# A change to a kernel

A Trainium2 kernel in Tile for eight cores. Each change is traced through the code before it is run; then its result is given, and at the end why.

## The inputs

From the reference program:

~~~python
kernel_name = 'mk_sandwich_d1_jaxref_r4_9164ea'
~~~

The reference program's inputs, by name, type and shape, before any split over the cores:

~~~text
L0_attn_x: bfloat16 [8, 512, 512]
L0_attn_w_qkv: bfloat16 [512, 1536]
L0_attn_w_o: bfloat16 [512, 512]
L0_ffn_ln1_w: bfloat16 [512]
L0_ffn_ln2_w: bfloat16 [512]
L0_ffn_kv_d_w: bfloat16 [512, 128]
L0_ffn_q_d_w: bfloat16 [512, 128]
L0_ffn_k_u_w: bfloat16 [128, 256]
L0_ffn_v_u_w: bfloat16 [128, 512]
L0_ffn_q_u_w: bfloat16 [128, 256]
L0_ffn_rope_k_w: bfloat16 [512, 256]
L0_ffn_rope_q_w: bfloat16 [128, 256]
L0_ffn_o_w: bfloat16 [512, 512]
L0_ffn_sh_gate: bfloat16 [512, 256]
L0_ffn_sh_up: bfloat16 [512, 256]
L0_ffn_sh_down: bfloat16 [256, 512]
L0_ffn_r_gate: bfloat16 [7, 512, 256]
L0_ffn_r_up: bfloat16 [7, 512, 256]
L0_ffn_r_down: bfloat16 [7, 256, 512]
L0_ffn_router_w: bfloat16 [512, 7]
L0_ffn_router_b: bfloat16 [7]
~~~

## The kernel

This version passes the check below. Parts that the changes do not touch are left out, as marked.

~~~python
import numpy as np
import ml_dtypes
import concourse.bass as bass
from concourse import mybir
from concourse.libnrt import PhysicalAddress, get_dma_mask_from_physical, logical_to_physical_core_id
AF = mybir.ActivationFunctionType
ALU = mybir.AluOpType
BF = mybir.dt.bfloat16
F32 = mybir.dt.float32
NB = 4
NH = 16
LAT_PE, LAT = 215.0, 130.0
SUM_LO, SUM_HI = 2.0 ** -80, 2.0 ** 80
LIMITS = {"g": 3, "s": 4, "gu": 2, "y": 2}
RESERVE = {"g": 1, "gu": 1, "y": 1}
BIAS = {"DVE": 300.0}
WINDOW = 40.0
STAGE = {
    "ln1": (344, 437, 345, 362),
    "qk": (196, -174, 124, 1310),
    "v": (258, 866, 157, -234),
    "a1": (-2127, 39, 1011, 37),
    "wo": (890, 595, 594, 860),
    "lat": (-62, 859, 452, 400),
    "a2": (-2197, 260, 83, -2198),
    "wo2": (845, 29, 341, 380),
    "rt": (-140, 195, 252, 250),
    "x1": (251, 1309, 261, 195),
    "side": (1727, 1327, 775, 438),
    "moe": (441, 889, 1212, 1503),
}
class Buf:
    def __init__(self, make, cls=None):
        self.make, self.cls, self.tile, self.slot = make, cls, None, None
        self.writers, self.readers, self.left = [], [], 0
    @property
    def t(self):
        if self.tile is None:
            self.tile = self.make()
        return self.tile
    def __getitem__(self, k):
        return self.t[k]
class Sched:
    def __init__(self, limits):
        self.ops, self.limits = [], limits
    def op(self, eng, dur, reads, writes, fn, prio=0.0):
        if not isinstance(eng, (list, tuple)):
            eng, dur, fn = [eng], [dur], [fn]
        i = len(self.ops)
        preds = set()
        for b in reads:
            preds.update(b.writers)
        for b in writes:
            preds.update(b.readers)
        for b in set(reads) | set(writes):
            b.left += 1
        for b in reads:
            b.readers.append(i)
        for b in writes:
            b.writers.append(i)
        preds.discard(i)
        self.ops.append((eng, dur, preds, list({*reads, *writes}), fn, prio))
        return i
    def run(self):
# ... lines 65 to 67 left out
        npred = [len(o[2]) for o in ops]
        for i, o in enumerate(ops):
            for p in o[2]:
                succ[p].append(i)
# ... lines 72 to 77 left out
        while avail:
            cands = []
            res = dict(RESERVE, s=4 if any(b.cls == "s" and b.slot is None for i in avail for b in ops[i][3]) else 0)
            for i in avail:
                eng, dur, preds, bufs, fn, prio = ops[i]
                est = ready_t[i]
                ok, need = True, {}
                for b in bufs:
                    if b.cls is not None and b.slot is None:
                        need[b.cls] = need.get(b.cls, 0) + 1
                for c, k in need.items():
                    sl = slots.get(c, [])
                    if c in used:
                        if c in ("gu", "y"):
                            held = sum(max(used[d], res[d]) for d in used if d != c)
                        else:
                            held = sum(used.values()) - used[c]
                        sl = banks if used[c] + k <= self.limits[c] and held + used[c] + k <= 8 else []
                    if len(sl) < k:
                        ok = False
# ... lines 98 to 112 left out
            for b in bufs:
                if b.cls is not None and b.slot is None:
                    sl = banks if b.cls in used else slots[b.cls]
                    sl.remove(min(sl))
                    b.slot = True
                    if b.cls in used:
                        used[b.cls] += 1
                b.left -= 1
                if b.left == 0 and b.cls is not None:
                    (banks if b.cls in used else slots[b.cls]).append(end + LAT)
                    if b.cls in used:
                        used[b.cls] -= 1
            for j in succ[i]:
                pe = ops[j][0][0] == "PE"
                lat = 2000.0 if eng == "SP" else 0.0 if (eng == "PE" and pe) else LAT_PE if eng == "PE" or pe else LAT
                ready_t[j] = max(ready_t[j], end + lat)
                npred[j] -= 1
# ... lines 130 to 136 left out
class Direct:
    def __init__(self):
        self.limits = {}
    def op(self, eng, dur, reads, writes, fn, prio=0.0):
        (fn[0] if isinstance(fn, list) else fn)()
def input_shard_spec():
    return {"L0_attn_x": (("core_a", "core_b", "hbm"), None, None)}
def _tables():
    bf = ml_dtypes.bfloat16
    ident = np.eye(128, dtype=np.float32)
    t = np.arange(512, dtype=np.float32)
    def tab(hd):
        inv = (1.0 / 10000.0 ** (np.arange(0, hd, 2, dtype=np.float32) / hd)).astype(np.float32)
        ang = np.outer(inv, t).astype(np.float32)
        return np.cos(ang), np.sin(ang)
    c, s = tab(32)
    cos1 = np.tile(np.concatenate([c, c], 0), (4, 1))
    sin1 = np.tile(np.concatenate([s, s], 0), (4, 1))
    c, s = tab(16)
    one, zero = np.ones((16, 512), np.float32), np.zeros((16, 512), np.float32)
    cos2 = np.tile(np.concatenate([one, c, c], 0), (4, 1))
    sin2 = np.tile(np.concatenate([zero, s, s], 0), (4, 1))
    p1 = np.zeros((128, 128), np.float32)
    p2 = np.zeros((128, 128), np.float32)
    for h in range(4):
        b = 32 * h
        for i in range(16):
            p1[b + 16 + i, b + i] = -1.0
            p1[b + i, b + 16 + i] = 1.0
        for i in range(8):
            p2[b + 24 + i, b + 16 + i] = -1.0
            p2[b + 16 + i, b + 24 + i] = 1.0
    e = np.zeros((4, 128, 128), np.float32)
    for j in range(8):
        odd, r, c0 = j // 4, 16 * j, 32 * (j % 4) + 16
        for i in range(16):
            e[odd, r + i, c0 + i] = 1.0
        for i in range(8):
            e[2 + odd, r + 8 + i, c0 + i] = -1.0
            e[2 + odd, r + i, c0 + 8 + i] = 1.0
    cosu, sinu = np.tile(np.concatenate([c, c], 0), (8, 1)), np.tile(np.concatenate([s, s], 0), (8, 1))
    small = np.concatenate([ident, p1, p2, *e], 1).astype(bf)
    big = np.concatenate([cos1, sin1, cos2, sin2, cosu, sinu], 1).astype(bf)
    return small, big
def kernel(tc, ins, outs):
    nc = tc.nc
    V, A, G, PE = nc.vector, nc.scalar, nc.gpsimd, nc.tensor
    x_in = ins["L0_attn_x"][0]
    EPS = 1e-5
    SC = float(1.0 / np.sqrt(32.0))
    small_np, big_np = _tables()
    small_d = nc.inline_tensor(small_np, name="c_small")
    big_d = nc.inline_tensor(big_np, name="c_big")
    out = outs[0]
    with (
        tc.sbuf_pool(name="w", bufs=1) as wp,
        tc.sbuf_pool(name="act", bufs=2) as ap,
        tc.sbuf_pool(name="pp", bufs=6) as ppool,
        tc.sbuf_pool(name="al", bufs=1) as al,
        tc.psum_pool(name="ps", bufs=1) as ps,
    ):
        S = Sched(dict(LIMITS))
        def keep(t):
            b = Buf(None)
            b.tile = t
            return b
        def load(dst, src, bytes_, buf, dst_tile=None):
            S.op("SP", max(385.0, bytes_ / 330.0), [], [buf], lambda: nc.sync.dma_start(out=dst, in_=src), -1000.0)
        x_t = [wp.tile([128, 512], BF, name=f"x{b}") for b in range(NB)]
        small = wp.tile([128, 896], BF, name="small")
        big = al.tile([128, 4, 512], BF, name="big", offset=16384)
        wqkv = [al.tile([128, 4, 512], BF, name=f"wqkv{i}", offset=4096 * i) for i in range(3)]
        wo1 = al.tile([128, 4, 512], BF, name="wo1", offset=20480)
        lnw = wp.tile([128, 2, 4], BF, name="lnw")
        wlat_r = al.tile([128, 4, 256], BF, name="wlat_r", offset=12288)
        wrk_r = al.tile([128, 4, 256], BF, name="wrk_r", offset=14336)
        wku_r = wp.tile([128, 3, 256], BF, name="wku_r")
        wvu = wp.tile([128, 512], BF, name="wvu")
        wo2 = al.tile([128, 4, 512], BF, name="wo2", offset=24576)
        wrt = wp.tile([128, 4, 7], BF, name="wrt")
        rbb = wp.tile([128, 7], BF, name="rbb")
        wgu = [wp.tile([128, 4, 512], BF, name=f"wgu{e}") for e in range(8)]
        wdn = [wp.tile([128, 2, 512], BF, name=f"wdn{e}") for e in range(8)]
        mhalf = wp.tile([128, 2], F32, name="mhalf")
        iota8 = wp.tile([128, 8], F32, name="iota8")
        lnwf = wp.tile([128, 2, 4], F32, name="lnwf")
        vaug = [[wp.tile([128, NH, 33], BF, name=f"vaug{a}_{b}") for b in range(NB)] for a in range(2)]
        wlat = wp.tile([128, 4, 256], BF, name="wlat")
        wrk = al.tile([128, 4, 256], BF, name="wrk", offset=28672)
        tabu = al.tile([128, 2, 512], BF, name="tabu", offset=30720)
        wku = wp.tile([128, NH, 32], BF, name="wku")
        wq2 = wp.tile([128, NH, 32], BF, name="wq2")
        ident, P1, P2 = small[:, 0:128], small[:, 128:256], small[:, 256:384]
        spread = lambda i: small[:, 384 + 128 * i:512 + 128 * i]
        X = [keep(t) for t in x_t]
        SMALL, SMALL2, TAB = keep(small), keep(small), [keep(big), keep(big), keep(tabu)]
        WQKV = [keep(t) for t in wqkv]
        WO1, WO2, WVU, WRT, RBB, LNW = keep(wo1), keep(wo2), keep(wvu), keep(wrt), keep(rbb), keep(lnw)
        WLATR, WRKR, WKUR = keep(wlat_r), keep(wrk_r), [keep(wku_r) for _ in range(3)]
        WLAT, WRK, WKU, WQ2 = keep(wlat), keep(wrk), keep(wku), keep(wq2)
        WGU, WDN = [keep(t) for t in wgu], [keep(t) for t in wdn]
        MHALF, IOTA, LNWF = keep(mhalf), keep(iota8), keep(lnwf)
        VA = [[keep(vaug[a][b]) for b in range(NB)] for a in range(2)]
        K1 = 1024
        wq_v = ins["L0_attn_w_qkv"].rearrange("(k p) c -> p k c", p=128)
        rows = lambda n: ins["L0_ffn_" + n].rearrange("(k p) c -> p k c", p=128)
        load(x_t[0][:], x_in[0:128, :], 128 * K1, X[0])
        load(small[:, 0:256], small_d[:, 0:256], 64 * K1, SMALL)
        load(wqkv[0][:], wq_v[:, :, 0:512], 512 * K1, WQKV[0])
        load(x_t[1][:], x_in[128:256, :], 128 * K1, X[1])
        load(big[:, 0:2, :], big_d[:, 0:1024].rearrange("p (a t) -> p a t", a=2), 256 * K1, TAB[0])
        load(wqkv[1][:], wq_v[:, :, 512:1024], 512 * K1, WQKV[1])
        load(x_t[2][:], x_in[256:384, :], 128 * K1, X[2])
        load(wqkv[2][:], wq_v[:, :, 1024:1536], 512 * K1, WQKV[2])
        load(x_t[3][:], x_in[384:512, :], 128 * K1, X[3])
        load(wo1[:], ins["L0_attn_w_o"].rearrange("(k p) c -> p k c", p=128), 512 * K1, WO1)
        load(lnw[:, 0, :], ins["L0_ffn_ln1_w"].rearrange("(k p) -> p k", p=128), 1, LNW)
        load(lnw[:, 1, :], ins["L0_ffn_ln2_w"].rearrange("(k p) -> p k", p=128), 1, LNW)
        load(wlat_r[:, :, 0:128], rows("kv_d_w"), 128 * K1, WLATR)
        load(wlat_r[:, :, 128:256], rows("q_d_w"), 128 * K1, WLATR)
        load(wrk_r[:], rows("rope_k_w"), 256 * K1, WRKR)
        load(small[:, 256:896], small_d[:, 256:896], 160 * K1, SMALL2)
        load(tabu[:], big_d[:, 2048:3072].rearrange("p (a t) -> p a t", a=2), 256 * K1, TAB[2])
        for i, n in enumerate(("k_u_w", "q_u_w", "rope_q_w")):
            load(wku_r[:, i, :], ins["L0_ffn_" + n][:, :], 64 * K1, WKUR[i])
        load(big[:, 2:4, :], big_d[:, 1024:2048].rearrange("p (a t) -> p a t", a=2), 256 * K1, TAB[1])
        load(wvu[:], ins["L0_ffn_v_u_w"][:, :], 128 * K1, WVU)
        load(wo2[:], rows("o_w"), 512 * K1, WO2)
        load(wrt[:], rows("router_w"), 8 * K1, WRT)
        load(rbb[:], ins["L0_ffn_router_b"][:].partition_broadcast(128), 1, RBB)
        for e in range(8):
            gs, us, ds_ = ((ins["L0_ffn_sh_" + n] if e == 0 else ins["L0_ffn_r_" + n][e - 1]) for n in ("gate", "up", "down"))
            load(wgu[e][:, :, 0:256], gs.rearrange("(k p) c -> p k c", p=128), 256 * K1, WGU[e])
            load(wgu[e][:, :, 256:512], us.rearrange("(k p) c -> p k c", p=128), 256 * K1, WGU[e])
            load(wdn[e][:], ds_.rearrange("(k p) c -> p k c", p=128), 256 * K1, WDN[e])
        both = ["DVE", "Pool"]
        def pool(dur, reads, writes, fn, prio):
            S.op("Pool", dur, reads, writes, fn, prio)
        pool(60, [], [MHALF], lambda: G.memset(mhalf[:], -0.5), -1)
        warm = wp.tile([128, 512], BF, name="warm")
        WARM = keep(warm)
        S.op("DVE", 200, [], [WARM], lambda: V.memset(warm[:], 0.0), -5)
        pwarm = Buf(lambda: ps.tile([128, 512], F32, name="pwarm", tag="bank", bufs=8), "g")
        for _ in range(8):
            S.op("PE", 427, [WARM], [pwarm], lambda: PE.matmul(pwarm[:], warm[:, 0:128], warm[:], start=True, stop=True), -5)
        for a in range(2):
            for b in range(NB):
                pool(80, [], [VA[a][b]], lambda t=vaug[a][b]: G.memset(t[:, :, 32:33], 1.0), 50 + 200 * a + 10 * b)
        pool(300, [], [WKU], lambda: G.memset(wku[:, :, 16:32], 0.0), 60)
        pool(200, [], [IOTA], lambda: G.iota(iota8[:], pattern=[[1, 8]], base=0, channel_multiplier=0,
                                             allow_small_or_imprecise_dtypes=True), 300)
        pool(100, [LNW], [LNWF], lambda: G.tensor_copy(lnwf[:], lnw[:]), 60)
        for k in range(4):
            S.op(both, [200, 894], [WLATR, LNWF], [WLAT], [lambda k=k, E=E: E.tensor_scalar(
                wlat[:, k, :], wlat_r[:, k, :], lnwf[:, 0, k:k + 1], None, op0=ALU.mult) for E in (V, G)], 70)
        for k in range(4):
            S.op(both, [200, 894], [WRKR, LNWF], [WRK], [lambda k=k, E=E: E.tensor_scalar(
                wrk[:, k, :], wrk_r[:, k, :], lnwf[:, 0, k:k + 1], None, op0=ALU.mult) for E in (V, G)], 80)
        for i, (dst, B, o0) in enumerate(((wku, WKU, 0), (wq2, WQ2, 0), (wq2, WQ2, 16))):
            S.op(both, [150, 336], [WKUR[i]], [B], [lambda i=i, dst=dst, o0=o0, E=E: E.tensor_copy(
                dst[:, :, o0:o0 + 16], wku_r[:, i, :].rearrange("p (h c) -> p h c", h=NH)) for E in (V, G)], 85)
        tri = wp.tile([128, 128], BF, name="tri")
        TRI = keep(tri)
        pool(60, [], [TRI], lambda: G.memset(tri[:], 1.0), 55)
        pool(240, [TRI], [TRI], lambda: G.affine_select(
            tri[:], tri[:], pattern=[[1, 128]], base=0, channel_multiplier=-1, compare_op=ALU.is_ge, fill=0.0), 55)
        GROUP = {"xT": ("T4", 6), "a1_oTs": ("T4", 6), "a2_oTs": ("T4", 6), "yT": ("T4", 6),
                 "xn": ("TK", 5), "hn": ("TK", 5), "o": ("TK", 5), "QT": ("QT", 5), "QT2": ("QT", 5)}
        def sb(name, shape, dt, bufs):
            pool = ppool if name.startswith("pt") else ap
            tag, bufs = GROUP.get(name, (name, bufs))
            S.limits.setdefault(tag, bufs)
            return Buf(lambda: pool.tile(list(shape), dt, name=name, tag=tag, bufs=bufs), tag)
        def pst(name, cls, shape=(128, 512), dt=F32):
            return Buf(lambda: ps.tile(list(shape), dt, name=name, tag="bank", bufs=8), cls)
        def per_block(name, shape, dt):
            return [keep(wp.tile(shape, dt, name=f"{name}{b}")) for b in range(NB)]
        KT = per_block("KT", [128, 4, 128], BF), per_block("KTb", [128, 4, 128], BF)
        U = per_block("U", [128, 512], F32)
        CSH = per_block("CSH", [128, 1], F32)
        H = per_block("H", [128, 512], F32)
        HT = per_block("HT", [128, 4, 128], BF)
        WT = per_block("WT", [128, 8], BF)
        OUT = [keep(wp.tile([128, 520 if b == 2 else 512], BF, name=f"OUT{b}")) for b in range(NB)]
        REC = wp.tile([128, 2, NB, NH], F32, name="REC")
        OUTP = [[keep(OUT[b].t) for _ in range(1 + (b == 3))] for b in range(NB)]
        RB, SAFE = [], False
        NPIECE = [1, 1, 1, 2]
        def rstd_of(src, sl, scale, bias, name, prio, on=("DVE", "Pool")):
            t = sb(name + "_t", [128, 1], F32, 4)
            r = sb(name + "_r", [128, 1], F32, 4)
            S.op(on, [75, 151], [src], [t], [lambda E=E: E.tensor_scalar(
                t[:], src[:, sl], scale, bias, op0=ALU.mult, op1=ALU.add) for E in (V, G)], prio)
            S.op("Pool", 510, [t, MHALF], [r], lambda: G.tensor_tensor(r[:], t[:], mhalf[:, 0:1], op=ALU.pow), prio)
            return r
        def stats(src, name, prio):
            st = sb(name + "_st", [128, 6], F32, 4)
            mv = sb(name + "_mv", [128, 2], F32, 4)
            S.op("DVE", 602, [src], [st], lambda: V.bn_stats(st[:], src[:]), prio)
            S.op("DVE", 75, [st], [mv], lambda: V.bn_aggr(mv[:], st[:]), prio)
            return mv
        def transpose4(src, name, prio, flat=lambda t: t[:]):
            pt = pst(name, "g", (128, 4, 128), BF)
            def f():
                for k in range(4):
                    PE.transpose(pt[:, k, :], flat(src)[:, 128 * k:128 * (k + 1)], ident)
            S.op("PE", 264, [src, SMALL], [pt], f, prio)
            return pt
        def copy4(src, name, prio, shape=(128, 4, 128), bufs=4):
            d = sb(name, shape, BF, bufs)
            n = int(np.prod(shape[1:]))
            S.op(["ACT", "DVE"], [50 + n * 0.834, 65 + n * 1.05], [src], [d], [lambda: A.copy(d[:], src[:]), lambda: V.tensor_copy(d[:], src[:])], prio)
            return d
        def rope(pq, a, b, dst, name, prio):
            qb = sb("qb", [128, 4, 128], BF, 4)
            S.op("ACT", 478, [pq], [qb], lambda: A.copy(qb[:], pq[:]), prio)
            pr = pst(name + "_rot", "g", (128, 4, 128))
            S.op("PE", 263, [qb, SMALL if a == 0 else SMALL2], [pr], lambda: PE.matmul(
                pr[:].rearrange("p a t -> p (a t)"), P1 if a == 0 else P2,
                qb[:].rearrange("p a t -> p (a t)"), start=True, stop=True), prio)
            cosb = big[:, 2 * a, 128 * b:128 * (b + 1)].unsqueeze(1).to_broadcast([128, 4, 128])
            sinb = big[:, 2 * a + 1, 128 * b:128 * (b + 1)].unsqueeze(1).to_broadcast([128, 4, 128])
            t1 = sb("t1", [128, 4, 128], BF, 3)
            t2 = sb("t2", [128, 4, 128], BF, 4)
            S.op(both, [335, 1107], [qb, TAB[a]], [t1], [lambda E=E: E.tensor_mul(t1[:], qb[:], cosb) for E in (V, G)], prio)
            S.op("DVE", 602, [pr, TAB[a]], [t2], lambda: V.tensor_mul(t2[:], pr[:], sinb), prio)
            S.op("DVE", 335, [t1, t2], [dst], lambda: V.tensor_add(dst[:], t1[:], t2[:]), prio)
        def attention(a, b, q, name, prio):
            nk = b + 1
            nh = {1: 4, 2: 2, 3: 1, 4: 1}[nk]
            ptiles = {}
            if nh == 4:
                groups = [[4 * t + r for t in range(4)] for r in range(4)]
            elif nh == 2:
                groups = [[4 * t + r for t in (2 * th, 2 * th + 1)] for th in range(2) for r in range(4)]
            else:
                groups = [[h] for h in range(NH)]
            o = sb("o", [128, NH, 32], BF, 4)
            def scores(quad):
                sps = [pst("s", "s", (128, nh, nk, 128)) for _ in quad]
                def f():
                    for i in range(nh):
                        for kb in range(nk):
                            for hs, sp in zip(quad, sps):
                                t, r = hs[i] // 4, hs[i] % 4
                                PE.matmul(sp[:, i, kb, :], KT[a][kb][32 * r:32 * r + 32, t, :],
                                          q[32 * r:32 * r + 32, t, :], start=True, stop=True)
                S.op("PE", 220 + nh * nk * 66, [q] + [KT[a][kb] for kb in range(nk)], sps, f, prio)
                for g0 in (0, 2):
                    pt = sb("pt", [128, 2 * nh, nk, 128], BF, 8)
                    def mask(lo, m, pt=pt):
                        d = lambda: pt[:, lo:lo + m, b, :]
                        S.op(both, [70 + m * 66, 124 + m * 114], [pt, TRI], [pt], [
                            lambda: V.tensor_mul(d(), d(), tri[:].unsqueeze(1).to_broadcast([128, m, 128])),
                            lambda: G.affine_select(d(), d(), pattern=[[0, m], [1, 128]], base=0,
                                                    channel_multiplier=-1, compare_op=ALU.is_ge, fill=0.0)], prio)
                    for j in range(2):
                        hs, sp = quad[g0 + j], sps[g0 + j]
                        S.op("ACT", 52 + nh * nk * 107, [sp], [pt], lambda pt=pt, sp=sp, j=j: A.activation(
                            pt[:, nh * j:nh * (j + 1), :, :], sp[:], AF.Exp, scale=SC), prio)
                        for i, h in enumerate(hs):
                            ptiles[h] = (pt, nh * j + i)
                        if nh > 1:
# ... lines 400 to 402 left out
            def safe_scores(hs, pt, i0):
                for i, h in enumerate(hs):
                    t, r = h // 4, h % 4
                    sp = pst("ss", "s", (128, nk, 128))
                    for kb in range(nk):
                        PE.matmul(sp[:, kb, :], q[32 * r:32 * r + 32, t, :], KT[a][kb][32 * r:32 * r + 32, t, :],
                                  start=True, stop=True)
                    sf, p = sb("f", [128, nk, 128], F32, 1), sb("sq", [128, nk, 128], BF, 1)
                    m = sb("ms", [128, 1], F32, 4)
                    A.copy(sf[:], sp[:])
                    G.affine_select(sf[:, b, :], sf[:, b, :], pattern=[[-1, 128]], base=0, channel_multiplier=1,
                                    compare_op=ALU.is_ge, fill=-3.0e38)
                    V.reduce_max(m[:], sf[:], axis=mybir.AxisListType.XY)
                    V.tensor_scalar(m[:], m[:], -SC, None, op0=ALU.mult)
                    A.activation(p[:], sf[:], AF.Exp, scale=SC, bias=m[:])
                    tp = pst("sT", "g", (128, nk, 128), BF)
                    for kb in range(nk):
                        PE.transpose(tp[:, kb, :], p[:, kb, :], ident)
                    V.tensor_copy(pt[:, i0 + i, :, :], tp[:])
                    ptiles[h] = (pt, i0 + i)
            def pv(po, h):
                pt, i = ptiles[h]
                def f():
                    for kb in range(nk):
                        PE.matmul(po[:, h % 8, :], pt[:, i, kb, :], VA[a][kb][:, h, :],
                                  start=(kb == 0), stop=(kb == nk - 1))
                S.op("PE", nk * 28, [pt] + [VA[a][kb] for kb in range(nk)], [po], f, prio)
            def norm(po, hf):
                rec = REC[:, a, b, 8 * hf:8 * hf + 8]
                rb = Buf(None)
                RB.append(rb)
                S.op("DVE", 115, [po], [rb], lambda: V.reciprocal(rec, po[:, :, 32]), prio)
                S.op("DVE", 335, [po, rb], [o], lambda: V.tensor_mul(
                    o[:, 8 * hf:8 * hf + 8, :], po[:, :, 0:32], rec.unsqueeze(2).to_broadcast([128, 8, 32])), prio)
            per_half = len(groups) // 2
            for hf in range(2):
                if nh == 4:
                    todo = groups if hf == 0 else []
                else:
                    todo = groups[hf * per_half:(hf + 1) * per_half]
                for i in range(0, len(todo), 4):
# ... lines 444 to 456 left out
        def proj512(lhs, w, W, name, prio):
            pp = pst(name, "g")
            def f(k0):
                for k in (k0, k0 + 1):
                    PE.matmul(pp[:], lhs[:, k, :], w[:, k, :], start=(k == 0), stop=(k == 3))
            S.op("PE", 526, [lhs, W], [pp], lambda: f(0), prio)
            S.op("PE", 526, [lhs, W, pp], [pp], lambda: f(2), prio)
            return pp
        def vcopy(pv, a, b, prio):
            S.op(["ACT", "DVE"], [478, 602], [pv], [VA[a][b]], [lambda f=f: f(
                VA[a][b][:, :, 0:32], pv[:].rearrange("p (h d) -> p h d", h=NH)) for f in (A.copy, V.tensor_copy)], prio)
        def pr(stage, b):
            return STAGE[stage][b]
        def chain(b):
# ... lines 471 to 474 left out
            S.op("DVE", 323, [X[b], mv, r], [xn], lambda: V.tensor_scalar(
                xn[:], X[b][:], mv[:, 0:1], r[:], op0=ALU.subtract, op1=ALU.mult), prio)
            xT = copy4(transpose4(xn, "xT_p", prio), "xT", prio)
            prio = pr("qk", b)
            def qk(pq, i, t):
                def f():
                    for k in range(4):
                        PE.matmul(pq[:, t, :], wqkv[i][:, k, 128 * t:128 * (t + 1)], xT[:, k, :],
                                  start=(k == 0), stop=(k == 3))
                S.op("PE", 264, [xT, WQKV[i]], [pq], f, prio)
            QT = sb("QT", [128, 4, 128], BF, 4)
# ... lines 486 to 498 left out
            S.op("DVE", 663, [pa, ra, X[b]], [U[b]], lambda: V.scalar_tensor_tensor(
                U[b][:], pa[:], ra[:], X[b][:], op0=ALU.mult, op1=ALU.add), prio)
# ... lines 501 to 508 left out
            S.op("DVE", 396, [U[b], mv2, r2], [y], lambda: V.tensor_scalar(
                y[:], U[b][:], mv2[:, 0:1], r2[:, 1:2], op0=ALU.subtract, op1=ALU.mult), prio)
# ... lines 511 to 518 left out
            def latf(j):
                for k in range(4):
                    PE.matmul(pl[:, j, :], wlat[:, k, 128 * j:128 * (j + 1)], yT[:, k, :],
                              start=(k == 0), stop=(k == 3))
# ... lines 523 to 526 left out
            def kr(u):
                for k in range(4):
                    PE.matmul(pu[:, u, :], wrk[:, k, 128 * u:128 * (u + 1)], yT[:, k, :], start=(k == 0), stop=(k == 3))
# ... lines 530 to 533 left out
                S.op("DVE", 335, [pu, TAB[2]], [tu[i]], lambda i=i: V.tensor_mul(
                    tu[i][:], pu[:], tabu[:, i, 128 * b:128 * (b + 1)].unsqueeze(1).to_broadcast([128, 2, 128])), prio)
            pk = pst("pk2", "g", (128, 4, 128))
            def kf():
                for t in range(4):
                    PE.matmul(pk[:, t, :], wku[:, 4 * t:4 * t + 4, :].rearrange("p h c -> p (h c)"), lat[:, 0, :],
                              start=True, stop=False)
                    for i in range(2):
                        PE.matmul(pk[:, t, :], spread(2 * i + t % 2), tu[i][:, t // 2, :], start=False, stop=(i == 1))
# ... lines 543 to 546 left out
            def qf():
                for t in range(4):
                    PE.matmul(pq2[:, t, :], wq2[:, 4 * t:4 * t + 4, :].rearrange("p h c -> p (h c)"), lat[:, 1, :],
                              start=True, stop=True)
# ... lines 551 to 560 left out
            S.op("DVE", 663, [y, irms, po], [H[b]], lambda: V.scalar_tensor_tensor(
                H[b][:], y[:], irms[:], po[:], op0=ALU.mult, op1=ALU.add), prio)
# ... lines 563 to 566 left out
            S.op("DVE", 396, [H[b], rr], [hn], lambda: V.tensor_scalar(hn[:], H[b][:], rr[:], None, op0=ALU.mult), prio)
            ht = transpose4(hn, "hT_p", prio)
            S.op("DVE", 602, [ht, LNWF], [HT[b]], lambda: V.tensor_mul(
                HT[b][:], ht[:], lnwf[:, 1, :].unsqueeze(2).to_broadcast([128, 4, 128])), prio)
            prio = pr("rt", b)
            prt = pst("prt", "g", (128, 7))
            def rf():
                for k in range(4):
                    PE.matmul(prt[:], HT[b][:, k, :], wrt[:, k, :], start=(k == 0), stop=(k == 3))
# ... lines 576 to 580 left out
            S.op("DVE", 76, [prt, RBB], [z], lambda: V.tensor_add(z[:], prt[:], rbb[:]), prio)
            S.op("ACT", 99, [z], [z], lambda: A.activation(z[:], z[:], AF.Exp, scale=-1.0), prio)
            S.op("DVE", 72, [z], [z], lambda: V.tensor_scalar(z[:], z[:], 1.0, None, op0=ALU.add), prio)
            S.op("Pool", 30, [], [s], lambda: G.memset(s[:, 7:8], -1.0), prio)
            S.op("DVE", 113, [z], [s], lambda: V.reciprocal(s[:, 0:7], z[:]), prio)
            S.op("DVE", 77, [s], [m8], lambda: V.max(m8[:], s[:]), prio)
            S.op("DVE", 77, [s, m8], [i8], lambda: V.max_index(i8[:], m8[:], s[:]), prio)
            S.op("DVE", 130, [m8], [den], lambda: V.tensor_scalar(den[:], m8[:, 0:1], m8[:, 1:2], 16.0, op0=ALU.add, op1=ALU.mult), prio)
            S.op("DVE", 75, [den], [den], lambda: V.reciprocal(den[:], den[:]), prio)
            S.op("DVE", 130, [m8, den], [wn], lambda: V.tensor_scalar(wn[:], m8[:, 0:2], den[:], None, op0=ALU.mult), prio)
            S.op("Pool", 125, [i8], [i8f], lambda: G.tensor_copy(i8f[:], i8[:, 0:2]), prio)
            for j in range(2):
                S.op("Pool", 363, [i8f, wn, IOTA], [w2], (lambda j=j: G.tensor_scalar(
                    w2[:, j, :], iota8[:], i8f[:, j:j + 1], wn[:, j:j + 1], op0=ALU.is_equal, op1=ALU.mult)), prio)
            S.op("Pool", 157, [w2], [WT[b]], lambda: G.tensor_add(WT[b][:], w2[:, 0, :], w2[:, 1, :]), prio)
        def moe(b):
            prio = pr("moe", b)
            WB = sb("WB", [128, 8, 128], BF, 2)
            S.op("Pool", 80, [], [WB], lambda: G.memset(WB[:, 0, :], 1.0 / 16.0), prio)
            def wbc(lo, n):
                pw = pst("pw", "g", (128, n, 128))
                def f():
                    for j in range(n):
                        PE.matmul(pw[:, j, :], WT[b][:, lo + j:lo + j + 1].to_broadcast([128, 128]), ident,
                                  start=True, stop=True)
                S.op("PE", 66 * n, [WT[b]], [pw], f, prio)
                S.op("ACT", 50 + 107 * n, [pw], [WB], lambda: A.copy(WB[:, 1 + lo:1 + lo + n, :], pw[:]), prio)
            py = pst("py", "y")
            fold = b == NB - 1
            if fold:
                Hb = sb("sq", [128, 512], BF, 1)
                S.op("ACT", 520, [H[b]], [Hb], lambda: A.copy(Hb[:], H[b][:]), prio)
                S.op("PE", 263, [Hb, SMALL], [py], lambda: PE.matmul(py[:], ident, Hb[:], start=True, stop=False), prio)
            def gate_up(e0, n):
                pg, pu = pst("pg", "gu", (128, n, 2, 128)), pst("pu", "gu", (128, n, 2, 128))
                def proj(dst, i, o0):
                    for j in range(2):
                        for k in range(4):
                            PE.matmul(dst[:, i, j, :], wgu[e0 + i][:, k, o0 + 128 * j:o0 + 128 * (j + 1)], HT[b][:, k, :],
                                      start=(k == 0), stop=(k == 3))
                th, sg = sb("th", [128, n, 2, 128], F32, 2), sb("sg", [128, n, 2, 128], BF, 4)
# ... lines 622 to 624 left out
                S.op("DVE", 60 + n * 300, [th, pg], [sg], lambda: V.scalar_tensor_tensor(
                    sg[:], th[:], 1.0, pg[:], op0=ALU.add, op1=ALU.mult), prio)
                S.op(both, [68 + n * 134, 140 + n * 484], [sg, WB], [sg], [lambda E=E: E.tensor_mul(
                    sg[:], sg[:], WB[:, e0:e0 + n, :].unsqueeze(2).to_broadcast([128, n, 2, 128])) for E in (V, G)], prio)
                for i in range(n):
                    S.op("PE", 528, [HT[b], WGU[e0 + i]], [pu], (lambda i=i: proj(pu, i, 256)), prio)
                S.op("DVE", 65 + n * 270, [sg, pu], [sg], lambda: V.tensor_mul(sg[:], sg[:], pu[:]), prio)
                return sg
            def down(hh, e0, n):
                def dn(i):
                    for j in range(2):
                        PE.matmul(py[:], hh[:, i, j, :], wdn[e0 + i][:, j, :], start=(e0 + i == 0 and j == 0 and not fold),
                                  stop=(e0 + i == 7 and j == 1))
                for i in range(n):
                    S.op("PE", 526, [hh, WDN[e0 + i]], [py], (lambda i=i: dn(i)), prio)
            def last_expert():
                pg, pus = pst("pg", "gu", (128, 2, 128)), [pst("pu", "gu", (128, 128)) for _ in range(2)]
                th, sg = sb("th", [128, 2, 128], F32, 2), [sb("sg", [128, 128], BF, 4) for _ in range(2)]
                def proj(dst, c):
                    for k in range(4):
                        PE.matmul(dst, wgu[7][:, k, c:c + 128], HT[b][:, k, :], start=(k == 0), stop=(k == 3))
                for j in range(2):
                    S.op("PE", 264, [HT[b], WGU[7]], [pg], lambda j=j: proj(pg[:, j, :], 128 * j), prio)
                S.op("ACT", 266, [pg], [th], lambda: A.activation(th[:], pg[:], AF.Tanh, scale=0.5), prio)
                for j in range(2):
                    S.op("DVE", 200, [th, pg], [sg[j]], lambda j=j: V.scalar_tensor_tensor(
                        sg[j][:], th[:, j, :], 1.0, pg[:, j, :], op0=ALU.add, op1=ALU.mult), prio)
                    S.op("DVE", 128, [sg[j], WB], [sg[j]], lambda j=j: V.tensor_mul(sg[j][:], sg[j][:], WB[:, 7, :]), prio)
                for j in range(2):
                    S.op("PE", 264, [HT[b], WGU[7]], [pus[j]], lambda j=j: proj(pus[j][:], 256 + 128 * j), prio)
                    S.op("DVE", 200, [sg[j], pus[j]], [sg[j]], lambda j=j: V.tensor_mul(sg[j][:], sg[j][:], pus[j][:]), prio)
                for j in range(2):
                    S.op("PE", 263, [sg[j], WDN[7]], [py], lambda j=j: PE.matmul(
                        py[:], sg[j][:], wdn[7][:, j, :], start=False, stop=(j == 1)), prio)
            for lo, n in ((0, 4), (4, 3)):
                wbc(lo, n)
            steps = [(0, 2), (2, 2), (4, 2), (6, 2)] if b < NB - 1 else [(0, 2), (2, 2), (4, 2), (6, 1), (7, 1)]
            for e0, n in steps:
                if e0 < 7:
                    down(gate_up(e0, n), e0, n)
                else:
                    last_expert()
            f, fm = sb("f", [128, 512], F32, 1), sb("fu", [128, 512], F32, 1)
            if fold:
                f = py
            else:
                S.op("DVE", 602, [py, H[b]], [f], lambda: V.tensor_add(f[:], py[:], H[b][:]), prio)
            mv = stats(f, "lnf", prio)
            r = rstd_of(mv, slice(1, 2), 1.0, EPS, "lnf", prio, ["DVE"] if b == NB - 1 else both)
            S.op("DVE", 602 if fold else 396, [f, mv], [fm], lambda: V.tensor_scalar(fm[:], f[:], mv[:, 0:1], None, op0=ALU.subtract), prio)
            n = NPIECE[b]
            for i in range(n):
                c = slice(512 // n * i, 512 // n * (i + 1))
                S.op("DVE", 60 + 600 // n, [fm, r, U[b]], [OUTP[b][i]], lambda c=c: V.scalar_tensor_tensor(
                    OUT[b][:, c], fm[:, c], r[:], U[b][:, c], op0=ALU.mult, op1=ALU.add), prio)
        def check():
            c = sb("fu", [128, 128], F32, 1)
            cnt, bad = sb("cnt", [128, 1], F32, 1), sb("badp", [128, 1], BF, 1)
            flat = REC[:].rearrange("p a b h -> p (a b h)")
            S.op("DVE", 200, RB, [c], lambda: V.tensor_scalar(c[:], flat, 1.0 / SUM_HI, None, op0=ALU.is_ge), 900)
            S.op("DVE", 250, [c], [c], lambda: V.scalar_tensor_tensor(
                c[:], flat, 1.0 / SUM_LO, c[:], op0=ALU.is_le, op1=ALU.mult), 900)
            S.op("DVE", 200, [c], [cnt], lambda: V.reduce_sum(cnt[:], c[:], axis=mybir.AxisListType.X), 900)
            S.op("DVE", 75, [cnt], [bad], lambda: V.tensor_scalar(bad[:], cnt[:], 127.5, None, op0=ALU.is_lt), 900)
            pb = pst("pbad", "g", (128, 1))
            S.op("PE", 66, [bad, ONES], [pb], lambda: PE.matmul(pb[:], ones[:], bad[:], start=True, stop=True), 900)
            S.op("DVE", 75, [pb], [OUTP[2][0]], lambda: V.tensor_copy(OUT[2][:, 512:520], pb[:].to_broadcast([128, 8])), 900)
        def gather(direct):
            width = [520 if b == 2 else 512 // NPIECE[b] for b in range(NB)]
            parts = [(b, i, p0, p1) for b in range(NB) for i in range(NPIECE[b])
                     for p0, p1 in (((0, 64), (64, 128)) if b == NB - 1 else ((0, 128),))]
            every, cc, ctx = [], [], []
            ENTER, LAND = Buf(None), {p: Buf(None) for p in parts}
            def enter():
                every.extend(al.tile([128, NPIECE[b], 8, width[b]], BF, name=f"every{b}", offset=(0, 8192, 24576, 16384)[b])
                             for b in range(NB))
                ctx.append(tc.collective(replica_groups=[list(range(8))], shared_outs=[t[:] for t in every], sems=len(parts)))
                cc.append(ctx[0].__enter__())
            def send(j, b, i, p0, p1):
                cc[0].remote_dma_broadcast_einops(every[b][p0:p1, i], OUT[b][p0:p1, width[b] * i:width[b] * (i + 1)],
                                                  remote_sem=cc[0].sems[j], repeat="R p f -> S p R f")
            def store(b, i, p0, p1):
                w = 512 // NPIECE[b]
                nc.sync.dma_start(out=out[:, 128 * b + p0:128 * b + p1, w * i:w * (i + 1)].rearrange("r p d -> p r d"),
                                  in_=every[b][p0:p1, i, :, 0:w])
            S.op("Pool", 2000, [], [ENTER, *WQKV, WO1, WO2, WLATR, WRKR, WRK, *TAB], enter, 990)
            def send_to_root():
                for arm in tc.SwitchCoreId([mybir.EngineType.Pool, mybir.EngineType.SP]):
                    rank = arm.logical % 8
                    phys = lambda r: logical_to_physical_core_id(arm.logical - rank + r, arm.node_id_4)
                    mask = lambda r: get_dma_mask_from_physical(phys(r), phys(0))
                    pa = PhysicalAddress.from_phys(phys(0), node_id=arm.node_id_4)
                    for j, (b, i, p0, p1) in enumerate(parts):
                        if b == NB - 1:
                            cc[0].remote_dma(every[b][p0:p1, i, rank, :], OUT[b][p0:p1, width[b] * i:width[b] * (i + 1)],
                                             remote_sem=cc[0].sems[j], pid=pa.pnc, routing_id=pa.rid, dma_engine_mask=mask(rank))
                    if rank == 0:
                        total = sum(bin(mask(r)).count("1") for r in range(8))
                        for j, (b, i, p0, p1) in enumerate(parts):
                            if b == NB - 1:
                                cc[0].wait_inc(cc[0].sems[j], total, acquire=[every[b][p0:p1, i]])
                                store(b, i, p0, p1)
            bcast = [p for p in parts if p[0] < NB - 1 or not direct]
            for j, part in enumerate(bcast):
                b, i, sent = part[0], part[1], Buf(None)
                S.op("Pool", 60, [ENTER, OUTP[b][i]], [sent], lambda j=j, part=part: send(j, *part), pr("moe", b))
                S.op("NET", 500 + 2950 // (NPIECE[b] * (2 if b == NB - 1 else 1)), [sent], [LAND[part]], lambda: None, 0)
            last = Buf(None)
            for j, part in enumerate(bcast):
                b, i, p0, p1 = part
                S.op("Pool", 45, [LAND[part], last], [LAND[part], last], lambda j=j, part=part: cc[0].wait_inc(
                    cc[0].sems[j], 16, acquire=[every[part[0]][part[2]:part[3], part[1]]]), 5000)
                S.op("SP", 400, [LAND[part]], [], lambda part=part: store(*part), 5000)
            if direct:
                S.op("Pool", 100, [last, *OUTP[NB - 1]], [last], send_to_root, 5500)
            S.op("Pool", 10, [last], [], lambda: ctx[0].__exit__(None, None, None), 6000)
            return lambda: every[2]
        ones = wp.tile([128, 128], BF, name="ones")
        ONES = keep(ones)
# ... lines 744 to 753 left out
        fsum, fint = wp.tile([128, 1], F32, name="fsum"), wp.tile([128, 1], mybir.dt.int32, name="fint")
# ... lines 755 to 757 left out
        with tc.If(unsafe > 0):
            S, SAFE = Direct(), True
            wqkv = [al.tile([128, 4, 512], BF, name=f"wqkv{i}", offset=4096 * i) for i in range(3)]
            wrk_r = al.tile([128, 4, 256], BF, name="wrk_r", offset=14336)
            big = al.tile([128, 4, 512], BF, name="big", offset=16384)
            wo1 = al.tile([128, 4, 512], BF, name="wo1", offset=20480)
            wo2 = al.tile([128, 4, 512], BF, name="wo2", offset=24576)
            wrk = al.tile([128, 4, 256], BF, name="wrk", offset=28672)
            tabu = al.tile([128, 2, 512], BF, name="tabu", offset=30720)
# ... lines 767 to 781 left out
~~~

## The check

Each version is built for the chip and then run in the instruction-level simulator with its race detector on. The run must end, and the outputs must be finite and agree with the reference within bounds. A version can fail by a data race, a semaphore race, a deadlock, NaN or inf, wrong values, a read of memory that it has not written, or a refusal by the build. The simulator fills memory that was never written with NaN and refuses most reads of bytes that still belong to an earlier tile. Tile gives a tile its slot at its first write; tiles of one tag take their slots in the order in which the code first writes them, while other ready work may be reordered; a deadlock over slots is found when the kernel is built.

## Change 1, to the kernel above

~~~diff
--- before.py
+++ after.py
@@ -15,6 +15,8 @@
 RESERVE = {"g": 1, "gu": 1, "y": 1}
 BIAS = {"DVE": 300.0}
 WINDOW = 40.0
+ROPE_DMA = (3, 1)
+SPREAD_DMA = 1
 STAGE = {
     "ln1": (344, 437, 345, 362),
     "qk": (196, -174, 124, 1310),
@@ -151,20 +153,20 @@
         return np.cos(ang), np.sin(ang)
     c, s = tab(32)
     cos1 = np.tile(np.concatenate([c, c], 0), (4, 1))
-    sin1 = np.tile(np.concatenate([s, s], 0), (4, 1))
+    sin1 = np.tile(np.concatenate([-s, s], 0), (4, 1))
     c, s = tab(16)
     one, zero = np.ones((16, 512), np.float32), np.zeros((16, 512), np.float32)
     cos2 = np.tile(np.concatenate([one, c, c], 0), (4, 1))
-    sin2 = np.tile(np.concatenate([zero, s, s], 0), (4, 1))
+    sin2 = np.tile(np.concatenate([zero, -s, s], 0), (4, 1))
     p1 = np.zeros((128, 128), np.float32)
     p2 = np.zeros((128, 128), np.float32)
     for h in range(4):
         b = 32 * h
         for i in range(16):
-            p1[b + 16 + i, b + i] = -1.0
+            p1[b + 16 + i, b + i] = 1.0
             p1[b + i, b + 16 + i] = 1.0
         for i in range(8):
-            p2[b + 24 + i, b + 16 + i] = -1.0
+            p2[b + 24 + i, b + 16 + i] = 1.0
             p2[b + 16 + i, b + 24 + i] = 1.0
     e = np.zeros((4, 128, 128), np.float32)
     for j in range(8):
@@ -188,6 +190,7 @@
     small_d = nc.inline_tensor(small_np, name="c_small")
     big_d = nc.inline_tensor(big_np, name="c_big")
     out = outs[0]
+    wrow = [nc.dram_tensor(f"wrow{b}", [8, 128], BF) for b in range(NB)]
     with (
         tc.sbuf_pool(name="w", bufs=1) as wp,
         tc.sbuf_pool(name="act", bufs=2) as ap,
@@ -350,16 +353,26 @@
         def rope(pq, a, b, dst, name, prio):
             qb = sb("qb", [128, 4, 128], BF, 4)
             S.op("ACT", 478, [pq], [qb], lambda: A.copy(qb[:], pq[:]), prio)
-            pr = pst(name + "_rot", "g", (128, 4, 128))
-            S.op("PE", 263, [qb, SMALL if a == 0 else SMALL2], [pr], lambda: PE.matmul(
-                pr[:].rearrange("p a t -> p (a t)"), P1 if a == 0 else P2,
-                qb[:].rearrange("p a t -> p (a t)"), start=True, stop=True), prio)
+            by_dma = b >= ROPE_DMA[a]
+            if by_dma:
+                pr = sb("qb", [128, 4, 128], BF, 4)
+                half = (16, 8)[a]
+                def swap():
+                    d, q = (t[:].rearrange("(g two i) a t -> two g i (a t)", two=2, i=half) for t in (pr, qb))
+                    for j in range(2):
+                        nc.sync.dma_start(out=d[j], in_=q[1 - j])
+                S.op("SP", 500, [qb], [pr], swap, prio)
+            else:
+                pr = pst(name + "_rot", "g", (128, 4, 128))
+                S.op("PE", 263, [qb, SMALL if a == 0 else SMALL2], [pr], lambda: PE.matmul(
+                    pr[:].rearrange("p a t -> p (a t)"), P1 if a == 0 else P2,
+                    qb[:].rearrange("p a t -> p (a t)"), start=True, stop=True), prio)
             cosb = big[:, 2 * a, 128 * b:128 * (b + 1)].unsqueeze(1).to_broadcast([128, 4, 128])
             sinb = big[:, 2 * a + 1, 128 * b:128 * (b + 1)].unsqueeze(1).to_broadcast([128, 4, 128])
             t1 = sb("t1", [128, 4, 128], BF, 3)
             t2 = sb("t2", [128, 4, 128], BF, 4)
             S.op(both, [335, 1107], [qb, TAB[a]], [t1], [lambda E=E: E.tensor_mul(t1[:], qb[:], cosb) for E in (V, G)], prio)
-            S.op("DVE", 602, [pr, TAB[a]], [t2], lambda: V.tensor_mul(t2[:], pr[:], sinb), prio)
+            S.op("DVE", 335 if by_dma else 602, [pr, TAB[a]], [t2], lambda: V.tensor_mul(t2[:], pr[:], sinb), prio)
             S.op("DVE", 335, [t1, t2], [dst], lambda: V.tensor_add(dst[:], t1[:], t2[:]), prio)
         def attention(a, b, q, name, prio):
             nk = b + 1
@@ -656,8 +669,18 @@
                 for j in range(2):
                     S.op("PE", 263, [sg[j], WDN[7]], [py], lambda j=j: PE.matmul(
                         py[:], sg[j][:], wdn[7][:, j, :], start=False, stop=(j == 1)), prio)
-            for lo, n in ((0, 4), (4, 3)):
-                wbc(lo, n)
+            if b < SPREAD_DMA:
+                for lo, n in ((0, 4), (4, 3)):
+                    wbc(lo, n)
+            else:
+                pw, ws = pst("pw", "g", (8, 128)), sb("ws", [8, 128], BF, 2)
+                S.op("PE", 66, [WT[b], SMALL], [pw], lambda: PE.matmul(pw[:], WT[b][:], ident, start=True, stop=True), prio)
+                S.op("ACT", 160, [pw], [ws], lambda: A.copy(ws[:], pw[:]), prio)
+                row = Buf(None)
+                S.op("SP", 100, [ws], [row], lambda: nc.sync.dma_start(out=wrow[b][:, :], in_=ws[:]), prio)
+                S.op("SP", 800, [row], [WB], lambda: nc.sync.dma_start(
+                    out=WB[:, 1:8, :].rearrange("p e t -> p (e t)"),
+                    in_=wrow[b][0:7, :].rearrange("e t -> (e t)").partition_broadcast(128)), prio)
             steps = [(0, 2), (2, 2), (4, 2), (6, 2)] if b < NB - 1 else [(0, 2), (2, 2), (4, 2), (6, 1), (7, 1)]
             for e0, n in steps:
                 if e0 < 7:
~~~

### Trace

1. The hunks, in order.
   - Constants `ROPE_DMA = (3, 1)` and `SPREAD_DMA = 1`.
   - Tables: the sign moves from `p1`, `p2` into `sin1`, `sin2`; `e` and `sinu` keep theirs.
   - `wrow`: four DRAM tensors `[8, 128]` bf16.
   - `rope`: for `b >= ROPE_DMA[a]`, a second tile of tag `qb` (4 slots) is filled by two SP DMAs instead of a PSUM tile by a matmul. The `t2` duration changes.
   - `moe`: for `b >= 1`, `WT[b]` is transposed into `pw` (8, 128), copied to `ws` (new tag, 2 slots), stored to `wrow[b]`, and loaded into `WB[:, 1:8, :]` on 128 partitions.

2. Signs. Does the matmul path for small b still match? Before, output row `b+i` received `-q[b+16+i] * s`. Now `p1[b + 16 + i, b + i] = 1.0` and the first half of `sin1` is `-s`, so the product is unchanged. The second half keeps `+1` and `+s`. For a=1, `[zero, -s, s]` has 16+8+8 = 32 rows, matching `p2[b + 24 + i, b + 16 + i] = 1.0`. `sinu` is built from `s` itself, and `e` keeps its -1. This closes.

3. Which ropes use the DMA? For a=0 only b=3; for a=1, b=1, 2, 3. With `half = (16, 8)[a]`, a=0 splits 128 partitions into g=4, two=2, i=16, and a=1 into g=8, two=2, i=8. Logically, `d[0] <- q[1]` and `d[1] <- q[0]` exchange neighbouring halves. For a=1 this also swaps within the 16 rows without rotation, but there `sin2` is zero and the source is finite. As flat indexing the arithmetic is correct and every row of `pr` is written.

4. How are those rows addressed? The tile is `[128, 4, 128]` bf16, 512 elements per partition. `"(g two i) a t -> two g i (a t)"` followed by `d[j]` gives, for a=0, dims g: step 32 rows, count 4; i: step 1 row, count 16; then 512 contiguous elements. The i dim is not the leading one and it steps whole partitions. For a=1 it is g: step 16 rows, count 8; i: step 1 row, count 8. Rows i of one half are adjacent, but g and i do not fold into one dim, because 16 × 1 row is not the 32-row step (8 against 16 for a=1). Both source and destination have the form.
   The Trainium skill's page on DMA lists exactly this: an SBUF-side DMA access pattern whose non-leading dim steps whole partitions is mis-addressed, since the partition comes from dim 0 alone and later steps run on inside that partition's row. The one exemption named is a destination walked through a shape register, which no line here sets up.

5. What follows on the first such transfer, a=1, b=1, j=0? Dim 0 selects destination partitions 0, 16, ..., 112. The i steps become 1024 bytes each inside those partitions: i=0 lands in `pr`, and i=1 to 7 land up to 8 KiB beyond its start, in whatever follows. Partitions 1 to 7 of `pr` are not reached. With j=1 the partitions are 8, 24, and so on. In all, 16 of 128 partitions of `pr` get data, yet `V.tensor_mul(t2[:], pr[:], sinb)` reads all 128. By the chip's rule the operand cannot express the intended swap. A build that enforces the rule refuses it; a run that follows the rule reads unwritten rows and overwrites neighbours; a simulator using flat indexing would give the intended values. The printed lines do not say which of the three applies here.

6. Do slots of `qb` deadlock? Each DMA rope holds two of four: `qb` until `t1` and the swap, `pr` until `t2`. Four ACT copies ahead of every swap would fill the tag. The loads at -1000 sum to about 36 us of SP time in the model, so SP could lag early. The DMA ropes are a=0 of block 3 (prio 1310 for `qk`) and the latent stage, which come behind other stages. The selection lines of `run` are left out, so this is possible but not shown.

7. `moe`, values. `PE.matmul(pw[:], WT[b][:], ident)` has lhsT [128, 8] and rhs [128, 128], so `pw[e, t] = WT[t, e]` in one bank. This equals what `wbc` broadcast. `ws` is written whole by ACT, which may read PSUM. The load takes rows 0 to 6, 896 contiguous elements, broadcast over 128 partitions in the manner of `rbb`; the destination `WB[:, 1:8, :]` is 7 × 128 = 896 elements per partition. Slot 0 comes from the Pool memset. Shapes close.

8. Is the DRAM round trip ordered? `row` is a `Buf(None)`, which orders emission only. The Trainium skill says two DMAs on one queue are not ordered, so the load needs a wait on the store. `wrow` is not from a pool; whether accesses to a plain DRAM tensor enter the dependency history is not visible in the code. If they do not, the load can race the store. This stays a second, uncertain fault.

9. The safe arm uses `Direct`, so the same `rope` and `moe` lines are traced again inside the `tc.If`, and the operands of step 4 exist there as well. The arm rewrites `wrow` in the same store-then-load order. Nothing new arises.

10. Weighing. The arithmetic of both rewrites is right. The fault met first is the swap's operand: a partition step in a non-leading dim on both SBUF sides, present on every schedule and in both arms. It is met when the instruction is built, before any value exists, if the rule is enforced there. The unordered `wrow` read is possible and comes later. The forecast is a refusal of the swap operand as one the hardware rules do not allow, with real doubt: flat handling of the pattern would let the version pass, and a faithful run would instead show unwritten reads.

Verdict before the run: the build refuses it (chance of passing: 40 in 100).

### Result

The version read memory that it had not written, or went out of bounds.

~~~text
concourse.bass_interp.WorkerFailure: Worker process crashed during simulation: 1 (exit code 1), 2 (exit code 1), 3 (exit code 1), 4 (exit code 1), 5 (exit code 1), 6 (exit code 1), 7 (exit code 1), 8 (exit code 1)
Worker 1 raised ValueError: qb_796: access pattern [[16384, 4], [1, 8192]] at element offset 8192, with 2-byte elements, spans bytes [0, 16384) of each partition, counted from the tensor's first byte there, but the tensor's bytes there are [0, 1024). On trn2 a run past the end does not wrap into the next partition: it lands on whatever is allocated after the tensor in the same one. Keep the access inside the tensor, or allocate one tensor that covers the whole range
(The other workers' errors are in this exception's `raised`, and on stderr.)
~~~

## Trying a fix

Steps 4 and 5 found it. The message shows `q[1]` for a=0: 16384 elements is 32 rows of 512, offset 8192 is row 16, and `i` merged with the row into [1, 8192], 16384 bytes against 1024. A repair needs one contiguous partition block per DMA.

~~~diff
--- before.py
+++ after.py
@@ -359,7 +359,7 @@
                 half = (16, 8)[a]
                 def swap():
-                    d, q = (t[:].rearrange("(g two i) a t -> two g i (a t)", two=2, i=half) for t in (pr, qb))
-                    for j in range(2):
-                        nc.sync.dma_start(out=d[j], in_=q[1 - j])
+                    for r in range(0, 128, half):
+                        s = r ^ half
+                        nc.sync.dma_start(out=pr[r:r + half, :, :], in_=qb[s:s + half, :, :])
                 S.op("SP", 500, [qb], [pr], swap, prio)
             else:
~~~

Each DMA now has one partition dim of 16 or 8 rows on both sides and 512 elements inside the row. The starts `r` cover all 128 rows once, and `r ^ half` names the neighbouring half. A swap becomes 8 or 16 DMAs in place of two, so more completions precede `t2`. The slots of `qb` and the store and load through `wrow` remain untested risks, the latter being the larger. Chance of passing: 77 in 100.

The patched version passed the check.

The run confirms that block-to-block copies keep every access inside its tile and give the right values; it was not run on a chip. The patch cures the fault, in the safe arm too, since both arms trace `rope`. It gives up the two-DMA swap for 8 or 16 smaller ones. "A repair needs one contiguous partition block per DMA" says too much: the rule asks only that an SBUF operand reach its partitions through dim 0, and the DMA page also allows the blocking to be done on the DRAM side. The `wrow` round trip was not tested alone.

## Why change 1 failed

By the Trainium skill's DMA page, the partition of an SBUF-side DMA operand comes from dim 0 alone, and later steps run on inside that partition's row. Before the change these lines were safe because a matmul with `P1` or `P2` moved values between partitions and read `qb` whole, with dim 0 stepping one row. The fault is real on a chip too: by that page such a DMA builds, runs and reads or overwrites neighbouring bytes (this kernel was not run there).

The trace in hindsight. Steps 4 and 5 reached the cause; step 10 then forecast a refusal "when the instruction is built". It was assumed that the builder might enforce the rule. The DMA page that step 4 relied on says the opposite: such a pattern "Builds and runs but mis-addresses", and only the plain transposed form is rejected. Read to its end, the row pointed to an out-of-bounds access found at run time.

Step 5 named "a=1, b=1, j=0" as the first such transfer. The message reports a=0: for a=1 the pattern would be `[[8192, 8], [1, 4096]]`. Its "16 of 128 partitions" is right for a=1; for a=0 it is 8. Step 4's list holds as the rearrange gives it; in the message `i` and the row are already joined into one contiguous run.

The patched version keeps the `qb` slots of step 6 and the `wrow` round trip of step 8. The check reported neither; this says nothing about a chip.

To carry over. When a rearrange splits the partition dim of an SBUF operand of a DMA, write out its [step, count] list and compare every dim after the first with one partition's row; only a destination walked through a shape register is exempt. By the skill's DMA page the build usually accepts such a pattern; where the later dim joins with the row into one contiguous run, as `i` did here, expect an out-of-bounds access rather than a refusal.
